# A change to a kernel

A Trainium2 kernel in Tile for eight cores. Each change is traced through the code before it is run; then its result is given, and at the end why.

## The reference

~~~python
import numpy as np
import jax
import jax.numpy as jnp
def _softmax(x, axis=-1):
    return jax.nn.softmax(x, axis=axis)
def _gelu(x):
    return jax.nn.gelu(x, approximate=True)
def _silu(x):
    return jax.nn.silu(x)
def _sigmoid(x):
    return jax.nn.sigmoid(x)
def _layernorm(x, axis=-1, eps=1e-05):
    m = jnp.mean(x, axis=axis, keepdims=True)
    v = jnp.var(x, axis=axis, keepdims=True)
    return (x - m) / jnp.sqrt(v + eps)
def _scatter_add(tgt, idx, src, axis=0):
    return tgt.at[idx].add(src)
def _segment_sum(src, seg, n):
    return jax.ops.segment_sum(src, seg, n)
kernel_name = 'mk_adaln_d1_jaxref_r4_faec64'
def setup_float32(seed: int=0):
    np.random.seed(seed)
    _w = jnp.asarray
    def _L0_attn_setup():
        import jax, jax.numpy as jnp
        import numpy as np
        Q_H, KV_H, DIM = (32, 8, 1024)
        HEAD_DIM = DIM // Q_H
        FACTOR = Q_H // KV_H
        BS, SL = (2, 512)
        key = jax.random.key(0)
        ks = jax.random.split(key, 9)
        s_in = 1.0 / np.sqrt(DIM)
        x = jax.random.normal(ks[0], (BS, SL, DIM), dtype=jnp.float32)
        wq_w = jax.random.uniform(ks[1], (DIM, Q_H * HEAD_DIM), jnp.float32, -s_in, s_in)
        wq_b = jax.random.uniform(ks[2], (Q_H * HEAD_DIM,), jnp.float32, -s_in, s_in)
        wk_w = jax.random.uniform(ks[3], (DIM, KV_H * HEAD_DIM), jnp.float32, -s_in, s_in)
        wk_b = jax.random.uniform(ks[4], (KV_H * HEAD_DIM,), jnp.float32, -s_in, s_in)
        wv_w = jax.random.uniform(ks[5], (DIM, KV_H * HEAD_DIM), jnp.float32, -s_in, s_in)
        wv_b = jax.random.uniform(ks[6], (KV_H * HEAD_DIM,), jnp.float32, -s_in, s_in)
        wo_w = jax.random.uniform(ks[7], (DIM, DIM), jnp.float32, -s_in, s_in)
        wo_b = jax.random.uniform(ks[8], (DIM,), jnp.float32, -s_in, s_in)
        return {'x': x, 'wq_w': wq_w, 'wq_b': wq_b, 'wk_w': wk_w, 'wk_b': wk_b, 'wv_w': wv_w, 'wv_b': wv_b, 'wo_w': wo_w, 'wo_b': wo_b}
    _L0_attn_in = _L0_attn_setup()
    def _L0_ffn_setup():
        import jax, jax.numpy as jnp
        import numpy as np
        LORA_SCALE = 16.0 / jnp.sqrt(16.0)
        TOP_K = 2
        key = jax.random.key(0)
        k1, k2, k3, k4 = jax.random.split(key, 4)
        B_, S, D, O, E, R = (4, 512, 1024, 1024, 4, 16)
        x = jax.random.normal(k1, (B_, S, D), dtype=jnp.float32)
        router_w = jax.random.normal(k2, (E, D), dtype=jnp.float32) * 0.02
        A = jax.random.normal(k3, (E, R, D), dtype=jnp.float32) * 0.02
        B = jax.random.normal(k4, (O,), dtype=jnp.float32)
        B = jax.random.normal(k4, (E, O, R), dtype=jnp.float32) * 0.02
        return {'x': x, 'router_w': router_w, 'A': A, 'B': B}
    _L0_ffn_in = _L0_ffn_setup()
    _L0_c = _w((lambda *s: np.random.randn(*s).astype(np.float32) * 0.05)(4, 1024))
    _L0_wmod = _w((lambda *s: np.random.randn(*s).astype(np.float32) * 0.05)(1024, 6 * 1024) * 1024 ** (-0.5))
    _d = {'L0_attn_x': _L0_attn_in['x'], 'L0_attn_wq_w': _L0_attn_in['wq_w'], 'L0_attn_wq_b': _L0_attn_in['wq_b'], 'L0_attn_wk_w': _L0_attn_in['wk_w'], 'L0_attn_wk_b': _L0_attn_in['wk_b'], 'L0_attn_wv_w': _L0_attn_in['wv_w'], 'L0_attn_wv_b': _L0_attn_in['wv_b'], 'L0_attn_wo_w': _L0_attn_in['wo_w'], 'L0_attn_wo_b': _L0_attn_in['wo_b'], 'L0_ffn_router_w': _L0_ffn_in['router_w'], 'L0_ffn_A': _L0_ffn_in['A'], 'L0_ffn_B': _L0_ffn_in['B'], 'L0_c': _L0_c, 'L0_wmod': _L0_wmod}
    _x0 = _d['L0_attn_x']
    _d['L0_attn_x'] = jax.random.normal(jax.random.fold_in(jax.random.key(0), 1), (4, 1024, 1024), dtype=_x0.dtype)
    del _x0
    return _d
def reference_float32(L0_attn_x, L0_attn_wq_w, L0_attn_wq_b, L0_attn_wk_w, L0_attn_wk_b, L0_attn_wv_w, L0_attn_wv_b, L0_attn_wo_w, L0_attn_wo_b, L0_ffn_router_w, L0_ffn_A, L0_ffn_B, L0_c, L0_wmod):
    def _L0_attn_ref(x, wq_w, wq_b, wk_w, wk_b, wv_w, wv_b, wo_w, wo_b):
        import jax, jax.numpy as jnp
        import numpy as np
        Q_H, KV_H, DIM = (32, 8, 1024)
        HEAD_DIM = DIM // Q_H
        FACTOR = Q_H // KV_H
        BS, SL = (2, 512)
        bs, sl, _ = x.shape
        q = (x @ wq_w + wq_b).reshape(bs, sl, Q_H, HEAD_DIM)
        k = (x @ wk_w + wk_b).reshape(bs, sl, KV_H, HEAD_DIM)
        v = (x @ wv_w + wv_b).reshape(bs, sl, KV_H, HEAD_DIM)
        qg = q.reshape(bs, sl, KV_H, FACTOR, HEAD_DIM)
        scale = 1.0 / jnp.sqrt(jnp.asarray(HEAD_DIM, x.dtype))
        attn = jnp.einsum('bqhfd,bkhd->bhfqk', qg, k) * scale
        att = jax.nn.softmax(attn, axis=-1)
        a = jnp.einsum('bhfqk,bkhd->bqhfd', att, v)
        a = a.reshape(bs, sl, DIM)
        return a @ wo_w + wo_b
    def _L0_ffn_ref(x, router_w, A, B):
        import jax, jax.numpy as jnp
        import numpy as np
        LORA_SCALE = 16.0 / jnp.sqrt(16.0)
        TOP_K = 2
        D = x.shape[-1]
        flat = x.reshape(-1, D)
        logits = flat @ router_w.T
        topk_vals, topk_idx = jax.lax.top_k(logits, TOP_K)
        sparse = jnp.full_like(logits, -jnp.inf)
        rows = jnp.arange(logits.shape[0])[:, None]
        sparse = sparse.at[rows, topk_idx].set(topk_vals)
        gates = jax.nn.softmax(sparse, axis=-1)
        mid = jnp.einsum('tf,erf->ter', flat, A)
        all_deltas = jnp.einsum('ter,eor->teo', mid, B) * LORA_SCALE
        delta = jnp.einsum('te,teo->to', gates, all_deltas)
        return delta.reshape(*x.shape[:-1], -1)
    x = L0_attn_x
    mod = (_silu(L0_c) @ L0_wmod).reshape(L0_c.shape[0], 6, 1, -1)
    sa, ca, ga, sb, cb, gb = (mod[:, 0], mod[:, 1], mod[:, 2], mod[:, 3], mod[:, 4], mod[:, 5])
    ga = (2 * (ga >= 0) - 1) * jnp.maximum(jnp.abs(ga), 0.25)
    gb = (2 * (gb >= 0) - 1) * jnp.maximum(jnp.abs(gb), 0.25)
    h = _layernorm(x, axis=-1) * (1 + ca) + sa
    x = x + ga * _L0_attn_ref(h, L0_attn_wq_w, L0_attn_wq_b, L0_attn_wk_w, L0_attn_wk_b, L0_attn_wv_w, L0_attn_wv_b, L0_attn_wo_w, L0_attn_wo_b)
    h = _layernorm(x, axis=-1) * (1 + cb) + sb
    x = x + gb * _L0_ffn_ref(h, L0_ffn_router_w, L0_ffn_A, L0_ffn_B)
    return x
_drawn_inputs = setup_float32
def setup_float32(seed=0):
    import zlib
    import numpy as np
    out = dict(_drawn_inputs(seed))
    spreads = {}
    factors = {'L0_attn_wq_w': 8.0,
     'L0_attn_wq_b': 8.0,
     'L0_attn_wk_w': 8.0,
     'L0_attn_wk_b': 64.0,
     'L0_attn_wv_w': 8.0,
     'L0_attn_wv_b': 8.0,
     'L0_attn_wo_w': 8.0,
     'L0_attn_wo_b': 64.0,
     'L0_ffn_router_w': 8.0,
     'L0_ffn_A': 7.579,
     'L0_ffn_B': 7.582}
    for name, (base, spread) in spreads.items():
        noise = np.random.default_rng([zlib.crc32(name.encode()), seed]).standard_normal(out[name].shape)
        drawn = base * np.exp(spread * noise) if base else spread * noise
        out[name] = jnp.asarray(drawn.astype(out[name].dtype))
    for name, factor in factors.items():
        out[name] = (out[name] * factor).astype(out[name].dtype)
    return out
def setup_inputs():
    return {k: jnp.asarray(v).astype(jnp.bfloat16) for k, v in setup_float32(0).items()}
def reference(**inputs):
    out = reference_float32(**{k: v.astype(jnp.float32) for k, v in inputs.items()})
    return jax.tree.map(lambda v: v.astype(jnp.bfloat16), out)
~~~

## The kernel

This version passes the check below.

~~~python
import contextlib
import math
import numpy as np
import concourse.bass as bass
import concourse.tile as tile
from concourse import mybir
from concourse.libnrt import PhysicalAddress, get_dma_mask_from_physical, logical_to_physical_core_id
F32 = mybir.dt.float32
F16 = mybir.dt.float16
BF16 = mybir.dt.bfloat16
ALU = mybir.AluOpType
AF = mybir.ActivationFunctionType
AX = mybir.AxisListType
PSUM = bass.MemoryType.PSUM
EXP_SHIFT = -72.0
CHUNKS = [(0, 1), (2,), (3,)]
UNITS = 3
PARTS = [[(0, 4), (4, 8)]] * 3 + [[(0, 4), (4, 7), (7, 8)]]
ENGINES_SAME, ENGINES_CROSS = 16, 8
SYNC_DEP = mybir.DependencyInfo(mybir.DependencyClass.Sync, mybir.DependencyReason.DATA)
def input_shard_spec():
    return {"L0_attn_x": (("core_a", "core_b"), "hbm", None)}
def _peer(arm, rank):
    phys = logical_to_physical_core_id(arm.logical - arm.logical % 8 + rank, arm.node_id_4)
    me = int(arm) % 128
    pa = PhysicalAddress.from_phys(phys, node_id=arm.node_id_4)
    mask = get_dma_mask_from_physical(me, phys)
    return {"pid": pa.pnc, "routing_id": pa.rid, "dma_engine_mask": mask}, bin(mask).count("1")
LARGE, SMALL, NONE = range(3)
class Jobs:
    def __init__(self):
        self.queue, self.now, self.held, self.closed = [], 0, None, False
    def add(self, name, gen, *behind, kind=LARGE):
        self.queue.append([name, gen, 0, kind, behind])
    def ready(self, *kinds):
        return next((j for j in self.queue if j[3] in kinds and self.may_run(j)), None)
    def may_run(self, job):
        return job[2] <= self.now and not any(k[0] in job[4] for k in self.queue)
    def advance(self, job):
        try:
            size, wait, held, job[3] = next(job[1])
        except StopIteration:
            size, wait, held = 0.0, 0, False
            self.queue.remove(job)
        job[2] = self.now + wait
        if held:
            self.held = job
        elif self.held is job:
            self.held = None
        return size
    def first_slot(self, credit):
        self.now += 1
        self.closed = False
        while credit > 0:
            job = self.held or self.ready(LARGE, SMALL)
            if job is None:
                return
            size = self.advance(job)
            credit -= size
            self.closed = size > 0 and self.held is None
            if self.closed:
                return
    def second_slot(self):
        if self.held is None and not self.closed and (job := self.ready(SMALL)):
            self.advance(job)
        seen = []
        while job := next((j for j in self.queue if j[3] == NONE and j not in seen), None):
            seen.append(job)
            while job in self.queue and job[3] == NONE and self.may_run(job):
                self.advance(job)
    def finish(self, name):
        while any(j[0] == name for j in self.queue):
            self.advance(self.held or next(j for j in self.queue if j[0] == name))
    def drain(self):
        while self.queue:
            self.now += 1
            for job in list(self.queue):
                if job in self.queue and self.may_run(job):
                    self.advance(job)
                    while self.held:
                        self.advance(job)
def kernel(tc, ins, outs):
    nc = tc.nc
    x, wmod, cin = ins["L0_attn_x"], ins["L0_wmod"], ins["L0_c"]
    wq, wk, wv, wo = (ins["L0_attn_w%s_w" % k] for k in "qkvo")
    bq, bk, bv, bo = (ins["L0_attn_w%s_b" % k] for k in "qkvo")
    router, A, B = ins["L0_ffn_router_w"], ins["L0_ffn_A"], ins["L0_ffn_B"]
    out = outs[0][:, :, :].rearrange("b s d -> (b s) d")
    groups = [list(range(8))]
    pool_only = [mybir.EngineType.Pool]
    in_order = {mybir.EngineType.PE, mybir.EngineType.Activation, mybir.EngineType.DVE}
    pid = nc.partition_id()
    batch = pid // 2
    def after(inst, *earlier):
        for e in earlier:
            tc.add_manual_dep(inst.ins, e.ins.name, SYNC_DEP, reason="keeps the DMA queues free for the exchange")
    with (
        tc.sbuf_pool(name="cst", bufs=1) as cst,
        tc.sbuf_pool(name="wrk", bufs=3) as wrk,
        tc.sbuf_pool(name="ppool", bufs=8) as ppool,
        tc.tile_pool(name="psO", bufs=1, space=PSUM) as psO,
        tc.tile_pool(name="psM", bufs=1, space=PSUM) as psM,
        tc.tile_pool(name="dram", bufs=1, space=bass.MemoryType.DRAM) as dram,
        contextlib.ExitStack() as stack,
    ):
        early_cm = tc.tile_pool(name="psE", bufs=6, space=PSUM)
        psE = early_cm.__enter__()
        nc.scalar.preload_act_table_set("natural_log_exp_and_others")
        csb = cst.tile([32, 128], BF16, name="csb")
        nc.sync.dma_start(csb[:], cin[:, :].rearrange("b (c p) -> (b c) p", p=128))
        ident_d = nc.inline_tensor(np.eye(128, dtype=np.float32))
        identf = cst.tile([128, 128], F32, name="identf")
        nc.scalar.dma_start(identf[:], ident_d[:])
        xs = cst.tile([128, 4, 1024], BF16, name="xs")
        xrows = x[0].rearrange("(t p) d -> p t d", p=128)
        wmA = cst.tile([128, 8, 256], BF16, name="wmA")
        wmB = cst.tile([128, 8, 512], BF16, name="wmB")
        wmv = wmod[:, :].rearrange("(c p) n -> p c n", p=128)
        for t in range(2):
            nc.sync.dma_start(xs[:, t], xrows[:, t])
        nc.sync.dma_start(wmA[:], wmv[:, :, bass.ds(pid * 256, 256)])
        for t in range(2, 4):
            nc.sync.dma_start(xs[:, t], xrows[:, t])
        wks = cst.tile([128, 8, 256], BF16, name="wks")
        nc.sync.dma_start(wks[:], wk[:, :].rearrange("(c p) n -> p c n", p=128))
        brow = cst.tile([10, 128], BF16, name="brow")
        for i in range(2):
            nc.gpsimd.dma_start(
                brow[4 * i : 4 * i + 4, :].rearrange("g (j d) -> g j d", j=4),
                bq[512 * i : 512 * i + 512].rearrange("(j f d) -> f j d", j=4, f=4),
            )
        nc.gpsimd.dma_start(brow[8:10, :], bk[:].rearrange("(g p) -> g p", p=128))
        bvb = cst.tile([128, 256], BF16, name="bvb")
        nc.gpsimd.dma_start(bvb[:], bv[:].unsqueeze(0).to_broadcast([128, 256]))
        mallA = cst.tile([128, 8, 8], F32, name="mallA")
        mallB = cst.tile([128, 8, 16], F32, name="mallB")
        KT = [cst.tile([128, 2, 512], F16, name="KT%d" % k) for k in range(2)]
        V = [[cst.tile([128, 4, 4, 33], F16, name="V%d%d" % (k, i)) for i in range(2)] for k in range(2)]
        land = dram.tile([3, 8, 128, 1024], BF16, name="land")
        last = cst.tile([128, 2, 8, 512], BF16, name="last")
        cc = stack.enter_context(tc.collective(
            replica_groups=groups, sems=11,
            shared_outs=[mallA[:], mallB[:], KT[1][:], V[1][0][:], V[1][1][:], land[:], last[:]],
        ))
        s_mod, s_k, s_v, s_y = cc.sems[0:2], cc.sems[2:4], cc.sems[4:6], cc.sems[6:11]
        stack.enter_context(tc.manual_schedule(engines=in_order))
        epsv = cst.tile([128, 1], F32, name="epsv")
        nc.vector.memset(epsv[:], 1e-5)
        sil = cst.tile([32, 128], F32, name="sil")
        nc.vector.tensor_scalar(sil[:], csb[:], -80.0, -1.0, ALU.max, ALU.mult)
        nc.scalar.activation(sil[:], sil[:], AF.Exp)
        nc.scalar.activation(sil[:], sil[:], AF.Ln, bias=1.0)
        nc.scalar.activation(sil[:], sil[:], AF.Exp, scale=-1.0)
        ident = cst.tile([128, 128], F16, name="ident")
        nc.vector.tensor_copy(ident[:], identf[:])
        identb = cst.tile([128, 128], BF16, name="identb")
        nc.vector.tensor_copy(identb[:], identf[:])
        silh = cst.tile([32, 128], F16, name="silh")
        nc.vector.tensor_mul(silh[:], sil[:], csb[:])
        tp = psM.tile([128, 32], F16, tag="m", name="tp")
        nc.tensor.transpose(tp[:], silh[:], ident[0:32, 0:32])
        silT = cst.tile([128, 4, 8], F16, name="silT")
        modA = cst.tile([128, 16], F32, name="modA")
        modB = cst.tile([128, 32], F32, name="modB")
        def modulation(wm, nb, mall, sem, mod):
            mps = psM.tile([128, nb, 4], F32, tag="m", name="mps")
            for c in range(8):
                for j in range(nb):
                    nc.tensor.matmul(
                        mps[:, j, :], wm[:, c, j * 128 : (j + 1) * 128], silT[:, :, c],
                        start=(c == 0 and j == 0), stop=(c == 7 and j == nb - 1),
                    )
            yield
            mloc = cst.tile([128, nb * 4], F32, name="mloc%d" % nb)
            evacs["mod%d" % nb] = nc.vector.tensor_copy(mloc[:], mps[:].rearrange("p j b -> p (j b)"))
            inc = cc.remote_dma_broadcast_einops(mall[:], mloc[:], remote_sem=sem, repeat="R p f -> S p R f")
            cc.wait_inc(sem, inc, acquire=[mall[:]])
            yield
            nc.vector.tensor_copy(
                mod[:], mall[:].rearrange("p r (j b) -> p (r j) b", b=4)[:, :, bass.ds(batch, 1)].rearrange("p n b -> p (n b)")
            )
            yield
        evacs = {}
        sa, ca = modA[:, 0:8], modA[:, 8:16]
        ga, sb, cb, gb = (modB[:, 8 * v : 8 * v + 8] for v in range(4))
        first_mod = modulation(wmA, 2, mallA, s_mod[0], modA)
        hT = [cst.tile([128, 512], F16, name="hT%d" % c) for c in range(8)]
        xh = cst.tile([128, 4, 1024], F16, name="xh", tag="xh_osb")
        tps = [psE.tile([128, 2, 512], F16, tag="e", name="tps%d" % k) for k in range(4)]
        warm = psO.tile([128, 512], F32, tag="o", name="warm")
        stats = [cst.tile([128, 12], F32, name="st%d" % t) for t in range(4)]
        mvs = [cst.tile([128, 4], F32, name="mv%d" % t) for t in range(4)]
        def ln_stats(t):
            nc.vector.bn_stats(stats[t][:, 0:6], xs[:, t, 0:512])
            nc.vector.bn_stats(stats[t][:, 6:12], xs[:, t, 512:1024])
            nc.vector.bn_aggr(mvs[t][:, 0:2], stats[t][:])
            nc.scalar.activation(mvs[t][:, 2:3], mvs[t][:, 1:2], AF.Ln, bias=epsv[:])
            nc.scalar.activation(mvs[t][:, 2:3], mvs[t][:, 2:3], AF.Exp, scale=-0.5)
        def ln_apply(t, on_act):
            mean, rstd, nmr = mvs[t][:, 0:1], mvs[t][:, 2:3], mvs[t][:, 3:4]
            if on_act:
                nc.vector.scalar_tensor_tensor(nmr, mean, -1.0, rstd, ALU.mult, ALU.mult)
                nc.scalar.activation(xh[:, t], xs[:, t], AF.Identity, bias=nmr, scale=rstd)
            else:
                nc.vector.tensor_scalar(xh[:, t], xs[:, t], mean, rstd, ALU.subtract, ALU.mult)
        def turn(t):
            for c in range(8):
                nc.tensor.transpose(tps[c // 2][:, c % 2, t * 128 : (t + 1) * 128], xh[:, t, c * 128 : (c + 1) * 128], ident[:])
        def warm_up(t, n):
            for k in range(n):
                nc.tensor.matmul(warm[:], identb[:], xs[:, t, 0:512], start=True, stop=True)
        bps = psM.tile([128, 10], BF16, tag="m", name="bps")
        bcol = cst.tile([128, 10], F32, name="bcol")
        ln_stats(0)
        nc.vector.tensor_copy(silT[:].rearrange("p b c -> p (b c)"), tp[:])
        warm_up(0, 5)
        ln_stats(1)
        ln_apply(0, True)
        next(first_mod)
        next(first_mod)
        ln_apply(1, True)
        turn(0)
        ln_stats(2)
        turn(1)
        ln_stats(3)
        ln_apply(2, False)
        warm_up(1, 1)
        nc.tensor.transpose(bps[:], brow[:], identb[0:10, 0:10])
        nc.vector.tensor_copy(bcol[:], bps[:])
        turn(2)
        next(first_mod)
        nc.vector.tensor_scalar_add(ca, ca, 1.0)
        ln_apply(3, False)
        turn(3)
        for c in (0, 2, 1, 3, 4, 6, 5, 7):
            src = tps[c // 2][:, c % 2]
            if c // 2 % 2 == 0:
                nc.vector.tensor_scalar(hT[c][:], src, ca[:, c : c + 1], sa[:, c : c + 1], ALU.mult, ALU.add)
            else:
                nc.scalar.activation(hT[c][:], src, AF.Identity, bias=sa[:, c : c + 1], scale=ca[:, c : c + 1])
        wqs = cst.tile([128, 8, 1024], BF16, name="wqs")
        wqv = wq[:, :].rearrange("(c p) n -> p c n", p=128)
        wvs = cst.tile([128, 8, 256], BF16, name="wvs")
        after(nc.sync.dma_start(wqs[:, :, 0:512], wqv[:, :, 0:512]), evacs["mod2"])
        after(nc.sync.dma_start(wvs[:], wv[:, :].rearrange("(c p) n -> p c n", p=128)), evacs["mod2"])
        for i in range(2):
            nc.gpsimd.memset(V[0][i][:, :, :, 32:33], 1.0)
        QT = cst.tile([128, 8, 512], F16, name="QT")
        wqg = wqs[:].rearrange("p c (i j f d) -> p c i f j d", i=2, j=4, f=4)
        def send_pair(dst, src, sem):
            for arm in tc.SwitchCoreId(pool_only):
                to, n = _peer(arm, (arm.logical % 8) ^ 1)
                assert n == ENGINES_SAME
                cc.remote_dma(dst, src, remote_sem=sem, **to)
            cc.wait_inc(sem, ENGINES_SAME, acquire=[dst])
        def k_proj(i, pool, tag, split=(1, 3, 5)):
            ps = pool.tile([128, 512], F32, tag=tag, name="kps")
            for n, c in enumerate((0, 2, 1, 3, 4, 6, 5, 7)):
                nc.tensor.matmul(ps[:], wks[:, c, i * 128 : (i + 1) * 128], hT[c][:], start=(n == 0), stop=(n == 7))
                if n in split:
                    yield 2.0, 0, True, LARGE
            if i == 0:
                for h in range(2):
                    nc.scalar.activation(KT[0][:, 0, 256 * h : 256 * h + 256], ps[:, 256 * h : 256 * h + 256], AF.Identity, bias=bcol[:, 8:9])
            else:
                nc.vector.tensor_scalar_add(KT[0][:, 1], ps[:], bcol[:, 9:10])
            send_pair(KT[1][:, i], KT[0][:, i], s_k[i])
            yield 2.0, 0, False, NONE
        ordered = {}
        def q_order(g):
            wqp = wrk.tile([128, 8, 128], BF16, name="wqp", tag="wqp", bufs=2)
            nc.vector.tensor_copy(wqp[:].rearrange("p c (j d) -> p c j d", d=32), wqg[:, :, g // 4, g % 4])
            return wqp
        def q_proj(g, pool, tag, split=(1, 3, 5)):
            wqp = ordered.pop(g) if g in ordered else q_order(g)
            ps = pool.tile([128, 512], F32, tag=tag, name="qps")
            for c in range(8):
                nc.tensor.matmul(ps[:], wqp[:, c], hT[c][:], start=(c == 0), stop=(c == 7))
                if c in split:
                    yield 2.0, 0, True, LARGE
            halves = (0, 256, 512) if g == 0 else (0, 512)
            for lo, hi in zip(halves, halves[1:]):
                nc.vector.tensor_scalar_add(QT[:, g, lo:hi], ps[:, lo:hi], bcol[:, g : g + 1])
            yield 2.0, 0, False, NONE
            if g < 7:
                ordered[g + 1] = q_order(g + 1)
            yield 0.0, 0, False, NONE
        def v_proj(i, pool, tag):
            ps = pool.tile([128, 4, 4, 32], F32, tag=tag, name="vps")
            for t in range(4):
                for c in range(8):
                    nc.tensor.matmul(
                        ps[:, t].rearrange("p j d -> p (j d)"), hT[c][:, t * 128 : (t + 1) * 128], wvs[:, c, i * 128 : (i + 1) * 128],
                        start=(c == 0), stop=(c == 7),
                    )
                if t < 3:
                    yield 3.0 if i == 0 and t == 1 else 2.0 if i else 1.5, 0, True, LARGE
            evacs["v%d" % i] = nc.vector.tensor_add(
                V[0][i][:, :, :, 0:32], ps[:],
                bvb[:, i * 128 : (i + 1) * 128].rearrange("p (j d) -> p j d", d=32).unsqueeze(1).to_broadcast([128, 4, 4, 32]),
            )
            send_pair(V[1][i][:], V[0][i][:], s_v[i])
            yield 2.0, 0, False, NONE
        ordered[0] = q_order(0)
        for gen in (k_proj(0, psE, "e"), q_proj(0, psE, "e")):
            for _ in gen:
                pass
        early_cm.__exit__(None, None, None)
        score_cm = tc.tile_pool(name="psS", bufs=2, space=PSUM, reuse_waits="tile")
        psS = score_cm.__enter__()
        wos = cst.tile([128, 8, 1024], BF16, name="wos")
        arows = cst.tile([68, 1024], BF16, name="arows")
        bsb = cst.tile([128, 8, 4, 16], BF16, name="bsb")
        bob = cst.tile([128, 1024], BF16, name="bob")
        def middle_loads():
            after(nc.sync.dma_start(wqs[:, :, 512:1024], wqv[:, :, 512:1024]), evacs["v0"])
            after(nc.sync.dma_start(wmB[:], wmv[:, :, bass.ds(2048 + pid * 512, 512)]), evacs["v0"])
            yield 0.0, 0, False, NONE
        def late_loads():
            first = nc.sync.dma_start(bob[:], bo[:].unsqueeze(0).to_broadcast([128, 1024]))
            after(first, evacs["mod4"])
            wov = wo[:, :].rearrange("(cc j f d) n -> j d cc f n", cc=2, j=4, f=4)
            for j in range(4):
                for i in range(2):
                    after(nc.sync.dma_start(wos[32 * j : 32 * j + 32, 4 * i : 4 * i + 4], wov[j, :, i]), evacs["mod4"])
            after(nc.sync.dma_start(arows[0:64, :], A[:, :, :].rearrange("e r d -> (e r) d")), evacs["mod4"])
            after(nc.sync.dma_start(arows[64:68, :], router[:, :]), evacs["mod4"])
            for e in range(4):
                after(nc.sync.dma_start(bsb[:, :, e], B[e].rearrange("(c p) r -> p c r", p=128)), evacs["mod4"])
        wog = wos[:].bitcast(F16)
        gabc = cst.tile([128, 1024], F16, name="gabc")
        gw = cst.tile([128, 1024], F32, name="gw")
        ART = cst.tile([128, 8, 68], F16, name="ART")
        ARM = cst.tile([128, 8, 68], F16, name="ARM")
        abias = cst.tile([128, 68], F32, name="abias")
        bg = cst.tile([128, 8, 64], F16, name="bg")
        BG = cst.tile([64, 1024], F16, name="BG")
        gah = cst.tile([128, 8], F16, name="gah")
        sbh = cst.tile([128, 8], F16, name="sbh")
        sgn = cst.tile([128, 8], F32, name="sgn")
        def second_modulation():
            mod = modulation(wmB, 4, mallB, s_mod[1], modB)
            next(mod)
            next(mod)
            yield 1.0, 0, False, NONE
            late_loads()
            yield 0.0, 4, False, NONE
            next(mod)
            nc.gpsimd.tensor_scalar_add(cb, cb, 1.0)
            for g_ in (ga, gb):
                nc.gpsimd.tensor_scalar(sgn[:], g_, 0.0, 2.0, ALU.is_ge, ALU.mult)
                nc.gpsimd.tensor_scalar_add(sgn[:], sgn[:], -1.0)
                nc.gpsimd.tensor_mul(g_, g_, sgn[:])
                nc.gpsimd.tensor_scalar_max(g_, g_, 0.25)
                nc.gpsimd.tensor_mul(g_, g_, sgn[:])
            nc.gpsimd.tensor_copy(gah[:], ga)
            nc.gpsimd.tensor_copy(sbh[:], sb)
            yield 0.0, 1, False, NONE
        def gates():
            for hf in range(2):
                ps = psM.tile([128, 512], F32, tag="m", name="gps")
                for k in range(4):
                    c = hf * 4 + k
                    nc.tensor.matmul(ps[:, k * 128 : (k + 1) * 128], gah[:, c : c + 1].to_broadcast([128, 128]), ident[:], start=True, stop=True)
                nc.vector.tensor_copy(gabc[:, hf * 512 : (hf + 1) * 512], ps[:])
                yield 1.0, 1, False, NONE if hf else SMALL
            nc.gpsimd.tensor_mul(gw[:], bob[:], gabc[:])
            for c in range(8):
                nc.vector.tensor_mul(wog[:, c], wos[:, c], gabc[:])
                yield 0.0, 1, False, NONE
        def ffn_weights():
            for hf in range(2):
                ps = psM.tile([128, 4, 68], BF16, tag="m", name="aps")
                for k in range(4):
                    c = hf * 4 + k
                    nc.tensor.transpose(ps[:, k], arows[:, c * 128 : (c + 1) * 128], identb[0:68, 0:68])
                nc.vector.tensor_copy(ART[:, hf * 4 : hf * 4 + 4], ps[:])
                for k in range(4):
                    c = hf * 4 + k
                    nc.vector.tensor_scalar_mul(ARM[:, c], ART[:, c], cb[:, c : c + 1])
                yield 1.0, 1, False, SMALL
            ps = psM.tile([128, 68], F32, tag="m", name="abps")
            for c in range(8):
                nc.tensor.matmul(ps[:], sbh[:, c : c + 1].to_broadcast([128, 128]), ART[:, c], start=(c == 0), stop=(c == 7))
            nc.vector.tensor_copy(abias[:], ps[:])
            yield 1.0, 1, False, NONE
            for c in range(8):
                nc.vector.tensor_scalar(bg[:, c], bsb[:, c].rearrange("p e r -> p (e r)"), gb[:, c : c + 1], 4.0, ALU.mult, ALU.mult)
            yield 1.0, 1, False, SMALL
            ps = psM.tile([64, 8, 128], F16, tag="m", name="bgps")
            for c in range(8):
                nc.tensor.transpose(ps[:, c], bg[:, c], ident[:])
            nc.vector.tensor_copy(BG[:], ps[:].rearrange("p c q -> p (c q)"))
            yield 2.0, 1, False, NONE
        scale = 1.0 / math.sqrt(32.0)
        osb = cst.tile([128, 4, 1024], F16, name="osb", tag="xh_osb")
        ptiles, otile, pv_left = {}, {}, {}
        def blocks(unit):
            ch, g, kg, j = unit
            kpu = 4 // len(CHUNKS[ch])
            return range(kg * kpu, (kg + 1) * kpu), CHUNKS[ch]
        def scores(units):
            sp = psS.tile([128, UNITS, 512], F32, tag="s", name="sp")
            n = len(units)
            for kk in range(4):
                for u, (ch, g, kg, j) in enumerate(units):
                    kts, tiles = blocks(units[u])
                    if kk < len(kts):
                        kt, nq = kts[kk], 128 * len(tiles)
                        nc.tensor.matmul(
                            sp[:, u, kk * nq : (kk + 1) * nq],
                            KT[kt // 4][32 * j : 32 * j + 32, g // 4, kt % 4 * 128 : (kt % 4 + 1) * 128],
                            QT[32 * j : 32 * j + 32, g, tiles[0] * 128 : tiles[0] * 128 + nq],
                            start=True, stop=True,
                        )
            pt = ppool.tile([128, UNITS, 512], BF16, tag="p", name="pt")
            nc.scalar.activation(pt[:, 0:n], sp[:, 0:n], AF.Exp, bias=EXP_SHIFT, scale=scale)
            for u in range(n):
                ptiles[units[u]] = pt[:, u]
        def pv(unit):
            ch, g, kg, j = unit
            kts, tiles = blocks(unit)
            n, t0 = len(tiles), tiles[0]
            whole = 8 * n
            left = pv_left.setdefault((ch, g), whole)
            if left == whole:
                otile[0] = psO.tile([128, n, 4, 33], F32, tag="o", name="ot")
            ot, pt = otile[0], ptiles.pop(unit)
            for k, kt in enumerate(kts):
                for t in range(n):
                    nc.tensor.matmul(
                        ot[:, t, j, :], pt[:, (k * n + t) * 128 : (k * n + t + 1) * 128], V[kt // 4][g // 4][:, kt % 4, j, :],
                        start=(left == whole and k == 0 and t == 0),
                        stop=(left == 1 and k == len(kts) - 1 and t == n - 1),
                    )
            pv_left[ch, g] = left - 1
            if left > 1:
                return False
            rl = wrk.tile([128, n, 4, 1], F32, name="rl", tag="rl")
            nc.vector.reciprocal(rl[:], ot[:, :, :, 32:33])
            nc.vector.tensor_mul(
                osb[:, t0 : t0 + n, g * 128 : (g + 1) * 128].rearrange("p t (j d) -> p t j d", d=32),
                ot[:, :, :, 0:32], rl[:].to_broadcast([128, n, 4, 32]),
            )
            for t in tiles:
                for k, (lo, hi) in enumerate(PARTS[t]):
                    if hi == g + 1:
                        jobs.add("part%d%d" % (t, k), project(t, lo, hi), "gates", "part%d%d" % (t, k - 1))
                        if hi == 8:
                            jobs.add("tail%d" % t, tail(t), "ffn", "part%d%d" % (t, k), kind=NONE)
            return True
        ysb = cst.tile([128, 4, 1024], BF16, name="ysb")
        late, x1s, sts = {}, {}, {}
        def bank(shape, dtype, name):
            pool, tag = (late["pool"], "l") if late else (psM, "m")
            return pool.tile(shape, dtype, tag=tag, name=name)
        def project(t, lo, hi):
            n = hi - lo
            if lo == 0:
                x1s[t] = wrk.tile([128, 1024], F32, name="x1", tag="x1", bufs=4)
                sts[t] = wrk.tile([128, 2, 6], F32, name="st2", tag="st2", bufs=4)
                nc.gpsimd.tensor_add(x1s[t][:], xs[:, t], gw[:])
            x1 = x1s[t]
            ps = bank([128, n, 128], F16, "otp")
            oT = wrk.tile([128, 4, 128], F16, name="oT", tag="oT")
            for c in range(n):
                nc.tensor.transpose(ps[:, c], osb[:, t, (lo + c) * 128 : (lo + c + 1) * 128], ident[:])
            if late:
                nc.scalar.copy(oT[:, 0:n], ps[:])
            else:
                nc.vector.tensor_copy(oT[:, 0:n], ps[:])
            yield n / 4, 1, False, LARGE
            for nh in range(2):
                cols = slice(nh * 512, (nh + 1) * 512)
                ps = bank([128, 512], F32, "wops")
                for c in range(n):
                    nc.tensor.matmul(ps[:], oT[:, c], wog[:, lo + c, cols], start=(c == 0), stop=(c == n - 1))
                    if c == 1 and n > 2:
                        yield 2.0, 0, True, LARGE
                nc.vector.tensor_add(x1[:, cols], ps[:], x1[:, cols])
                if hi == 8:
                    if not late:
                        yield 2.0, 0, False, NONE
                    nc.vector.bn_stats(sts[t][:, nh], x1[:, cols])
                yield 2.0, 0, False, LARGE
        def tail(t):
            final = t == 3
            x1 = x1s[t]
            mv = wrk.tile([128, 2], F32, name="mv2", tag="mv2")
            nc.vector.bn_aggr(mv[:], sts[t][:].rearrange("p a b -> p (a b)"))
            rstd = wrk.tile([128, 1], F32, name="rstd2", tag="rstd2")
            nc.scalar.activation(rstd[:], mv[:, 1:2], AF.Ln, bias=epsv[:])
            nc.scalar.activation(rstd[:], rstd[:], AF.Exp, scale=-0.5)
            yield 0.0, 1, False, NONE
            xh2 = wrk.tile([128, 1024], F16, name="xh2", tag="xh2")
            for nh in range(2):
                cols = slice(nh * 512, (nh + 1) * 512)
                nc.vector.tensor_scalar(xh2[:, cols], x1[:, cols], mv[:, 0:1], rstd[:], ALU.subtract, ALU.mult)
            yield 0.0, 1, False, LARGE
            ps = bank([128, 8, 128], F16, "htp")
            hT2 = wrk.tile([128, 8, 128], F16, name="hT2", tag="hT2")
            for c in range(8):
                nc.tensor.transpose(ps[:, c], xh2[:, c * 128 : (c + 1) * 128], ident[:])
            if final:
                nc.scalar.copy(hT2[:, 0:4], ps[:, 0:4])
                nc.vector.tensor_copy(hT2[:, 4:8], ps[:, 4:8])
            else:
                nc.vector.tensor_copy(hT2[:], ps[:])
            yield 2.0, 1, False, SMALL
            ps = bank([128, 68], F32, "mips")
            for c in range(8):
                nc.tensor.matmul(ps[:], hT2[:, c], ARM[:, c], start=(c == 0), stop=(c == 7))
            ml = wrk.tile([128, 72], F32, name="ml", tag="ml")
            nc.vector.memset(ml[:, 68:72], -3.0e38)
            nc.vector.tensor_add(ml[:, 0:68], ps[:], abias[:])
            top = wrk.tile([128, 8], F32, name="top", tag="top")
            yield 2.0, 0, False, NONE
            nc.vector.max(top[:], ml[:, 64:72])
            nm = wrk.tile([128, 1], F32, name="nm", tag="nm")
            nc.vector.tensor_scalar_mul(nm[:], top[:, 0:1], -1.0)
            yield 0.0, 1, False, NONE
            ex = wrk.tile([128, 4], F32, name="ex", tag="ex")
            nc.scalar.activation(ex[:], ml[:, 64:68], AF.Exp, bias=nm[:])
            yield 0.0, 1, False, NONE
            gt = wrk.tile([128, 4, 1], F32, name="gt", tag="gt")
            gs = wrk.tile([128, 1], F32, name="gs", tag="gs")
            nc.vector.scalar_tensor_tensor(
                gt[:].rearrange("p e o -> p (e o)"), ml[:, 64:68], top[:, 1:2], ex[:], ALU.is_ge, ALU.mult, accum_out=gs[:]
            )
            nc.vector.reciprocal(gs[:], gs[:])
            mg = wrk.tile([128, 4, 16], F16, name="mg", tag="mg")
            nc.vector.scalar_tensor_tensor(
                mg[:], ml[:, 0:64].rearrange("p (e r) -> p e r", r=16), gs[:], gt[:].to_broadcast([128, 4, 16]), ALU.mult, ALU.mult
            )
            yield 0.0, 1, False, SMALL
            ps = bank([64, 128], F16, "mgps")
            nc.tensor.transpose(ps[:], mg[:].rearrange("p e r -> p (e r)"), ident[:])
            mgT = wrk.tile([64, 128], F16, name="mgT", tag="mgT")
            nc.vector.tensor_copy(mgT[:], ps[:])
            yield 1.0, 1, False, SMALL
            for nh in range(2):
                cols = slice(nh * 512, (nh + 1) * 512)
                ps = bank([128, 512], F32, "dps")
                nc.tensor.matmul(ps[:], mgT[:], BG[:, cols], start=True, stop=True)
                nc.vector.tensor_add(ysb[:, t, cols], ps[:], x1[:, cols])
                if final:
                    send(t, nh)
                yield 1.0, 1, False, NONE if nh else SMALL
            if not final:
                send(t, None)
        ov = out.rearrange("(r t p) d -> t p r d", t=4, p=128)
        def send(t, nh):
            cols = slice(0, 1024) if nh is None else slice(nh * 512, (nh + 1) * 512)
            sem = s_y[t + (nh or 0)]
            whole = land[t] if nh is None else last[:, nh]
            for arm in tc.SwitchCoreId(pool_only):
                rank = arm.logical % 8
                if rank == 0:
                    cc.wait_inc(sem, 3 * ENGINES_SAME + 4 * ENGINES_CROSS, acquire=[whole])
                else:
                    to, n = _peer(arm, 0)
                    assert n == (ENGINES_SAME if rank < 4 else ENGINES_CROSS)
                    dst = land[t, rank] if nh is None else last[:, nh, rank]
                    cc.remote_dma(dst, ysb[:, t, cols], remote_sem=sem, **to)
            with tc.If(pid == 0):
                nc.sync.dma_start(ov[t, :, 0, cols], ysb[:, t, cols])
                if nh is None:
                    nc.sync.dma_start(ov[t, :, 1:8], land[t, 1:8].rearrange("r p d -> p r d"))
                else:
                    nc.sync.dma_start(ov[t, :, 1:4, cols], last[:, nh, 1:4])
                    nc.scalar.dma_start(ov[t, :, 4:8, cols], last[:, nh, 4:8])
        jobs = Jobs()
        jobs.add("q1", q_proj(1, psM, "m", (2, 5)))
        jobs.add("v0", v_proj(0, psM, "m"))
        jobs.add("middle", middle_loads(), "v0", kind=NONE)
        for g in (2, 3):
            jobs.add("q%d" % g, q_proj(g, psM, "m"))
        jobs.add("k1", k_proj(1, psM, "m"))
        jobs.add("v1", v_proj(1, psM, "m"))
        jobs.add("mod", second_modulation(), "v1")
        jobs.add("q4", q_proj(4, psM, "m"), "v1")
        jobs.add("gates", gates(), "mod")
        jobs.add("q5", q_proj(5, psM, "m"), "q4")
        jobs.add("ffn", ffn_weights(), "mod")
        for g in (6, 7):
            jobs.add("q%d" % g, q_proj(g, psM, "m"), "q%d" % (g - 1))
        runs = [(0, 0), (1, 0), (0, 4), (1, 4), (2, 0), (2, 4)]
        units = [(ch, g, kg, j) for ch, g0 in runs for g in range(g0, g0 + 4) for kg in range(2 * len(CHUNKS[ch])) for j in range(4)]
        steps = [units[k : k + UNITS] for k in range(0, len(units), UNITS)]
        done, group_end = [], False
        for n, step in enumerate(steps):
            for ch, g, kg, j in step:
                jobs.finish("q%d" % g)
                if g >= 4:
                    jobs.finish("k1")
            scores(step)
            values_first, group_end = jobs.closed and not group_end, False
            if not values_first:
                jobs.first_slot(3.0 if n < 6 else 2.0)
            if n >= 6:
                jobs.finish("v0")
                for _ in range(4):
                    if not units or units[0] not in done:
                        break
                    if units[0][1] == 4:
                        jobs.finish("v1")
                    if group_end := pv(units.pop(0)):
                        break
            if values_first:
                jobs.first_slot(3.0 if n < 6 else 2.0)
            jobs.second_slot()
            if n:
                done += steps[n - 1]
        while units:
            pv(units.pop(0))
        score_cm.__exit__(None, None, None)
        late["pool"] = stack.enter_context(tc.tile_pool(name="psL", bufs=6, space=PSUM, reuse_waits="tile"))
        jobs.drain()
~~~

## The check

Each version is built for the chip and then run in the instruction-level simulator with its race detector on. The run must end, and the outputs must be finite and agree with the reference within bounds. A version can fail by a data race, a semaphore race, a deadlock, NaN or inf, wrong values, a read of memory that it has not written, or a refusal by the build. The simulator fills memory that was never written with NaN and refuses most reads of bytes that still belong to an earlier tile. Tile gives a tile its slot at its first write; tiles of one tag take their slots in the order in which the code first writes them, while other ready work may be reordered; a deadlock over slots is found when the kernel is built.

## Change 1, to the kernel above

~~~diff
--- before.py
+++ after.py
@@ -12,9 +12,12 @@
 AF = mybir.ActivationFunctionType
 AX = mybir.AxisListType
 PSUM = bass.MemoryType.PSUM
-EXP_SHIFT = -72.0
+EXP_SHIFT = -85.0
+SAFE = (2.5e-34, 1e30)
 CHUNKS = [(0, 1), (2,), (3,)]
 UNITS = 3
+CHECKS = [((0, 1, 2), range(0, 4)), ((0, 1), range(4, 8)), ((2,), range(4, 8)), ((3,), range(8))]
+IN_ORDER = (mybir.EngineType.PE, mybir.EngineType.Activation, mybir.EngineType.DVE)
 PARTS = [[(0, 4), (4, 8)]] * 3 + [[(0, 4), (4, 7), (7, 8)]]
 ENGINES_SAME, ENGINES_CROSS = 16, 8
 SYNC_DEP = mybir.DependencyInfo(mybir.DependencyClass.Sync, mybir.DependencyReason.DATA)
@@ -88,7 +91,6 @@
     out = outs[0][:, :, :].rearrange("b s d -> (b s) d")
     groups = [list(range(8))]
     pool_only = [mybir.EngineType.Pool]
-    in_order = {mybir.EngineType.PE, mybir.EngineType.Activation, mybir.EngineType.DVE}
     pid = nc.partition_id()
     batch = pid // 2
     def after(inst, *earlier):
@@ -143,7 +145,7 @@
             shared_outs=[mallA[:], mallB[:], KT[1][:], V[1][0][:], V[1][1][:], land[:], last[:]],
         ))
         s_mod, s_k, s_v, s_y = cc.sems[0:2], cc.sems[2:4], cc.sems[4:6], cc.sems[6:11]
-        stack.enter_context(tc.manual_schedule(engines=in_order))
+        stack.enter_context(tc.manual_schedule(engines=set(IN_ORDER)))
         epsv = cst.tile([128, 1], F32, name="epsv")
         nc.vector.memset(epsv[:], 1e-5)
         sil = cst.tile([32, 128], F32, name="sil")
@@ -394,6 +396,65 @@
             yield 2.0, 1, False, NONE
         scale = 1.0 / math.sqrt(32.0)
         osb = cst.tile([128, 4, 1024], F16, name="osb", tag="xh_osb")
+        late, x1s, sts = {}, {}, {}
+        def bank(shape, dtype, name):
+            pool, tag = (late["pool"], "l") if late else (psM, "m")
+            return pool.tile(shape, dtype, tag=tag, name=name)
+        recips = cst.tile([128, 4, 8, 4], F32, name="recips")
+        ones = cst.tile([128, 1], F16, name="ones")
+        nc.gpsimd.memset(ones[:], 1.0)
+        def check(tiles, gs):
+            n = len(tiles) * len(gs) * 4
+            r = recips[:, tiles[0] : tiles[-1] + 1, gs[0] : gs[-1] + 1, :]
+            low = wrk.tile([128, len(tiles), len(gs), 4], F32, name="low", tag="low", bufs=1)
+            count = wrk.tile([128, 2], F32, name="count", tag="count", bufs=2)
+            counth = wrk.tile([128, 1], F16, name="counth", tag="counth", bufs=2)
+            nc.vector.tensor_scalar(low[:], r, SAFE[0], None, ALU.is_ge)
+            nc.vector.scalar_tensor_tensor(low[:], r, SAFE[1], low[:], ALU.is_le, ALU.mult, accum_out=count[:, 0:1])
+            nc.vector.tensor_copy(counth[:], count[:, 0:1])
+            ps = bank([1, 1], F32, "cps")
+            nc.tensor.matmul(ps[:], ones[:], counth[:], start=True, stop=True)
+            bad = wrk.tile([1, 1], mybir.dt.int32, name="bad", tag="bad", bufs=4)
+            nc.vector.tensor_scalar(bad[:], ps[:], -1.0, float(128 * n), ALU.mult, ALU.add)
+            yield 0.5, 1, False, LARGE
+            if tiles[-1] == 3:
+                jobs.finish("part32")
+            bad_rows = nc.values_load(bad[0:1, 0:1], engines=IN_ORDER, min_val=0, max_val=128 * n)
+            with tc.If(bad_rows, preferred_fallthrough_block=False):
+                for t in tiles:
+                    for g in gs:
+                        exact(t, g)
+                    if t == 3:
+                        for lo in (0, 4):
+                            for _ in project(t, lo, lo + 4):
+                                pass
+            yield 0.0, 0, False, LARGE
+        def exact(t, g):
+            i = g // 4
+            for j in range(4):
+                rows = slice(32 * j, 32 * j + 32)
+                pool, tag = (late["pool"], "l") if late else (psS, "s")
+                s2 = [pool.tile([128, 512], F32, tag=tag, name="s2") for _ in range(2)]
+                m = wrk.tile([128, 4], F32, name="m", tag="m4", bufs=1)
+                pe = wrk.tile([128, 8, 128], BF16, name="pe", tag="pe", bufs=1)
+                pT = wrk.tile([128, 8, 128], BF16, name="pT", tag="pT", bufs=1)
+                for k in range(2):
+                    nc.tensor.matmul(s2[k][:], QT[rows, g, t * 128 : (t + 1) * 128], KT[k][rows, i, :], start=True, stop=True)
+                    nc.vector.reduce_max(m[:, k : k + 1], s2[k][:], axis=AX.X)
+                nc.vector.tensor_max(m[:, 2:3], m[:, 0:1], m[:, 1:2])
+                nc.vector.tensor_scalar_mul(m[:, 3:4], m[:, 2:3], -scale)
+                for k in range(2):
+                    nc.scalar.activation(pe[:, 4 * k : 4 * k + 4].rearrange("p a b -> p (a b)"), s2[k][:], AF.Exp, bias=m[:, 3:4], scale=scale)
+                ps = bank([128, 8, 128], BF16, "ptp")
+                for c in range(8):
+                    nc.tensor.transpose(ps[:, c], pe[:, c], identb[:])
+                nc.vector.tensor_copy(pT[:], ps[:])
+                ps = bank([128, 33], F32, "ops")
+                for c in range(8):
+                    nc.tensor.matmul(ps[:], pT[:, c], V[c // 4][i][:, c % 4, j, :], start=(c == 0), stop=(c == 7))
+                r = recips[:, t, g, j : j + 1]
+                nc.vector.reciprocal(r, ps[:, 32:33])
+                nc.vector.tensor_scalar_mul(osb[:, t, g * 128 + 32 * j : g * 128 + 32 * j + 32], ps[:, 0:32], r)
         ptiles, otile, pv_left = {}, {}, {}
         def blocks(unit):
             ch, g, kg, j = unit
@@ -436,27 +497,28 @@
             pv_left[ch, g] = left - 1
             if left > 1:
                 return False
-            rl = wrk.tile([128, n, 4, 1], F32, name="rl", tag="rl")
-            nc.vector.reciprocal(rl[:], ot[:, :, :, 32:33])
+            rl = recips[:, t0 : t0 + n, g, :].unsqueeze(3)
+            nc.vector.reciprocal(rl, ot[:, :, :, 32:33])
             nc.vector.tensor_mul(
                 osb[:, t0 : t0 + n, g * 128 : (g + 1) * 128].rearrange("p t (j d) -> p t j d", d=32),
-                ot[:, :, :, 0:32], rl[:].to_broadcast([128, n, 4, 32]),
+                ot[:, :, :, 0:32], rl.to_broadcast([128, n, 4, 32]),
             )
+            for ts, gs in CHECKS:
+                if (tiles[-1], g) == (ts[-1], gs[-1]):
+                    jobs.add("check%d%d" % (ts[-1], gs[-1]), check(ts, gs), kind=SMALL)
             for t in tiles:
                 for k, (lo, hi) in enumerate(PARTS[t]):
                     if hi == g + 1:
-                        jobs.add("part%d%d" % (t, k), project(t, lo, hi), "gates", "part%d%d" % (t, k - 1))
+                        jobs.add("part%d%d" % (t, k), project(t, lo, hi), "gates", "part%d%d" % (t, k - 1), *(["check23", "check17", "check%d%d" % (t, g)] if t < 3 else []))
                         if hi == 8:
-                            jobs.add("tail%d" % t, tail(t), "ffn", "part%d%d" % (t, k), kind=NONE)
+                            jobs.add("tail%d" % t, tail(t), "ffn", "part%d%d" % (t, k), "check37", kind=NONE)
             return True
         ysb = cst.tile([128, 4, 1024], BF16, name="ysb")
-        late, x1s, sts = {}, {}, {}
-        def bank(shape, dtype, name):
-            pool, tag = (late["pool"], "l") if late else (psM, "m")
-            return pool.tile(shape, dtype, tag=tag, name=name)
         def project(t, lo, hi):
             n = hi - lo
-            if lo == 0:
+            if lo == 0 and t in x1s:
+                nc.vector.tensor_add(x1s[t][:], xs[:, t], gw[:])
+            elif lo == 0:
                 x1s[t] = wrk.tile([128, 1024], F32, name="x1", tag="x1", bufs=4)
                 sts[t] = wrk.tile([128, 2, 6], F32, name="st2", tag="st2", bufs=4)
                 nc.gpsimd.tensor_add(x1s[t][:], xs[:, t], gw[:])
@@ -613,6 +675,8 @@
                 done += steps[n - 1]
         while units:
             pv(units.pop(0))
+        jobs.finish("check17")
+        jobs.finish("check27")
         score_cm.__exit__(None, None, None)
         late["pool"] = stack.enter_context(tc.tile_pool(name="psL", bufs=6, space=PSUM, reuse_waits="tile"))
         jobs.drain()
~~~

### Trace

1. The diff, in order.
 - `EXP_SHIFT` goes from -72 to -85. `SAFE`, `CHECKS` and `IN_ORDER` are new.
 - `bank`, `late`, `x1s` and `sts` move up.
 - New SBUF tiles: `recips` [128,4,8,4] F32 and `ones`, with wrk tags `low`, `count`, `counth`, `bad`, `m4`, `pe`, `pT`.
 - `check` uses one `bank` tile [1,1], a `values_load` and a `tc.If`. `exact` uses two psS "s" tiles (late: psL "l") and two `bank` tiles.
 - `pv` writes reciprocals into `recips` instead of `rl`, and queues `check23`, `check17`, `check27`, `check37`.
 - Parts of tiles 0-2 wait behind checks. Every tail waits behind `check37`.
 - `project` gains a restart branch for a `t` already in `x1s`.
 - `check17` and `check27` are finished before the score pool closes.

2. Is there SBUF room? The `cst` tiles come to about 139,740 bytes per partition, `ppool` to 8 x 3072 = 24,576, and old `wrk` to about 38,400, so roughly 202,700. The change adds 512 + 2 + 192 + 16 + 4 + 16 + 16 + 2048 + 2048 = 4,854 and drops 96 for `rl`, giving about 207,500. The Trainium skill's SBUF page leaves about 208 KiB = 212,992, so some 5 KB remain before small padding.

3. PSUM: psO 1 + psM 1 + psS 2 x 3 = 8 banks. `exact` holds two "s" tiles out of two slots, and its two `bank` tiles come one after the other: `ptp` is copied to `pT` before `ops` is written. Late, psL has 6 banks. It fits.

4. Does the new shift leave finite sums? q entries have spread about 4.6 and k entries about 4.8, so scaled scores have spread about 22, varying with |q|. Row maxima lie very roughly between 28 and 155. Minus 85 gives e^-57 to e^70, so reciprocals are about 1e25 to 1e-31, inside `SAFE`. The branch should be untaken on this estimate.

5. Check arithmetic: `low` becomes 1 where safe; `accum_out` sums to at most 48, exact in F16. The matmul contracts 128 partitions, giving 128n, and `bad` = -128n + 128n = 0. `recips` slices: check23 reads tiles 0-2, g 0-3. Runs (0,0) and (1,0) wrote those before `(tiles[-1], g) == (2, 3)`. Check17, 27 and 37 likewise follow their last writer. Operands are DVE on SBUF or one PSUM input, and the matmul writes PSUM. Legal.

6. Can a part run before its check is queued? `may_run` sees only names now in the queue. part00 and part10 join at step 23, check23 at step 33. `gates` holds them: its last advance comes near step 37. So they still meet check23. With the branch untaken the values are the same either way.

7. Now `jobs.finish("part32")` inside check37. `finish` calls `advance` without `may_run`, so the condition "part32 behind part31 and gates" is skipped. Question: are part30 and part31 done by then? That depends on slots, so the job queue is run by hand.

8. First trips: step 0 gives q1 two held pieces (credit 3), step 1 ends q1, steps 2-3 v0, 4-5 q2, 6-9 q3, 10-13 k1, 14-17 v1, 18 `mod`, 19-22 q4, 23-26 q5, 27-28 `gates`, 29-31 `ffn`, 32-35 q6, 36 `ffn`, 37-40 q7. From step 6 the credit is 2, so one 2.0 piece fills a slot.

9. Middle: 41 is check23's first advance (0.5, closed); 42 ends check23 and starts part00. Each part of four head groups takes five slots: part00 to 46, part10 47-51, part20 from 52. pv of unit 159 falls in step 55, adding check17, which blocks part20 and takes that slot. part20 ends at 57. part01 runs 58-62, part11 starts at 63, and tail0 shares slots until 72. check27 takes 73.

10. End: part21 transposes at 74, tail1 takes 75, 76 and 79-81, and part21 takes 77-78 and 82-83. part30, queued near step 76, gets its first slot about step 84. There are 256 units, so 86 steps, and step 85 is the last. pv of unit 247 at step 84 queues part31, still behind part30. part31 has issued nothing when the loop ends. The hand count may be off by a slot or two, but part31 escapes only if part30's five slots are over before step 85, about four earlier.

11. The trailing pv calls queue check37, then part32 and tail3. Queue in `drain`: tail2, part30, part31, check37, part32, tail3. tail2 is blocked by check37, so the held part30 is the job that advances; the `while self.held` loop therefore does not spin on the wrong job.
 - Pass 1: part30 finishes column half 0. check37 issues its count and yields wait 1.
 - Pass 2: part30 finishes half 1. check37 resumes and `finish("part32")` runs the whole of part32. `x1s[3]` exists, so no KeyError. It adds head group 7 and, since `hi == 8`, executes `nc.vector.bn_stats(sts[t][:, nh], x1[:, cols])` on an x1 without groups 4-6.
 - Pass 3: part31 is released and transposes; check37 leaves; tail3, behind only "ffn", "part32" and "check37", takes `bn_aggr`.
 - Pass 4: part31 adds half 0, then tail3 normalises both halves into `xh2`; half 1 still lacks groups 4-6.
 - Pass 5: part31 adds half 1, after its use.

12. Does something redo this? The `project` calls inside `tc.If(bad_rows, ...)` would rebuild x1 and the statistics, but only when a row is bad; step 4 gives zero. Tile orders the accesses as written, so there is no race: the recorded order itself is wrong. In the old code part32 waited for part31 through `may_run`, and tail3 for part32.

13. Size: attention output has spread near 20, times a gate of at least 0.25, so three of eight head groups shift x1 by several units. The normalised input, the router's top two and the LoRA delta for tile 3 all change. That delta, scaled by at least 0.25, is of order units in the output. This is far beyond rounding.

14. Remaining places: `finish("check17")` and `finish("check27")` find those jobs already gone. The restart branch in `project` sits in the untaken If. How the builder treats tiles first written inside `tc.If` under the manual schedule is not printed, so no claim is made.

15. Ranking: space, banks, operands and the exponent range close on the lines quoted. The fault that follows on the computed schedule is part32 forced ahead of part31, leaving stale layer-norm statistics and a half-finished x1 for tile 3. The numbers are finite, nothing waits for ever, and all bytes are written. The forecast is wrong values.

Verdict before the run: it gives wrong values (chance of passing: 14 in 100).

### Result

The version gave wrong values.

~~~text
AssertionError: relative error 1.779060e-01 > 2e-2
assert 0.17790596986964022 < 0.02
~~~

## Trying a fix

Step 11 found it: `jobs.finish("part32")` skips `may_run`, so tile 3's `bn_stats` and tail3 precede part31. That explains the relative error 0.17790596986964022 against the bound 0.02. The repair must complete part30 and part31 before part32; finishing all three there preserves check37's restart.

~~~diff
--- before.py
+++ after.py
@@ -419,5 +419,6 @@
             yield 0.5, 1, False, LARGE
             if tiles[-1] == 3:
-                jobs.finish("part32")
+                for k in range(3):
+                    jobs.finish("part3%d" % k)
             bad_rows = nc.values_load(bad[0:1, 0:1], engines=IN_ORDER, min_val=0, max_val=128 * n)
             with tc.If(bad_rows, preferred_fallthrough_block=False):
~~~

part30, part31 and part32 now issue in order inside check37, so the last bn_stats see all eight head groups before tail3. A finished part makes its call a no-op, and gates ends long before. No tile is added. The parts share six late banks one after another, so a slot deadlock is unlikely. The remaining risk is a second numerical fault in the checks or in the conditional path, hidden by the first. Chance of passing: 88 in 100.

The patched version passed the check.

The pass bears out the cure: part30, part31 and part32 now end in order before the count is loaded (not run on a chip). It does not show which branch was taken. "now issue in order inside check37" is too wide: by steps 10 and 11 part30's instructions are issued before check37 resumes, so only part31 and part32 issue inside it. "tail3 precede part31" is too wide: by step 11 part31's transposes come before `bn_aggr`, and its half 0 before the normalisation; its half 1 comes after. The patch gives up interleaving part31 with other drain jobs; `finish` could instead honour each job's prerequisites.

## Why change 1 failed

The rule is Tile's: dependencies follow the order in which the code issues the accesses, so a wrong issue order gives wrong values and no race. Before the change nothing finished part32 early: `may_run` held it behind part31, and tail3 behind part32. The wrong order is in the program, so a chip would read the same incomplete x1 (not run).

The trace in hindsight. The forecast was right. Step 11 decided it, resting on the slot run of steps 8 to 10; steps 7, 10 and 11 hold. One sentence of step 1 is too wide: "Every tail waits behind `check37`" holds only once check37 is queued, and tail0 and tail1 end before that by steps 9 and 10. Recounted: 256 units, 86 steps, check37 queued in the trailing `pv` calls; the added SBUF is 4,854 bytes. Steps 4 and 13 rest on estimated spreads. Neither run shows whether a branch was taken. The pass of the patched version settles the doubts on space and on tiles first written inside `tc.If` as far as the build goes; in the simulator it vouches only for the paths that ran.

To carry over. When a change forces a queued job to finish early, check whether the forcing call honours that job's prerequisites, and run the drain passes by hand to see which of them have been issued by then.
